# A change to a kernel

A Trainium2 kernel in raw Bass. Each change is traced through the code before it is run; then its result is given, and at the end why.

## The inputs

From the reference program:

~~~python
kernel_name = 'mk_adj_ffn_d1_adj_r2_10da6a'
_drawn_inputs = setup_inputs
def setup_inputs(seed: int=0):
    np.random.seed(seed)
    _w = jnp.asarray
    def _rec_inputs():
        import jax
        import jax.numpy as jnp
        _gk = jax.random.key(seed)
        x = -0.0002928 + 1 * jax.random.normal(jax.random.fold_in(_gk, 1), (128, 64, 128), jnp.float32)
        _a = jax.random.bernoulli(jax.random.fold_in(_gk, 2), 0.125, (64, 64))
        _a = jnp.logical_or(_a, jnp.swapaxes(_a, -1, -2))
        _a = jnp.logical_or(_a, jnp.eye(64, dtype=bool))
        adj = _a.astype(jnp.int32)
        return (x, adj)
    x, adj = _rec_inputs()
    def _L0_gnn_setup():
        import jax, jax.numpy as jnp
        import numpy as np
        ALPHA = 0.2
        key = jax.random.key(seed)
        k1, k2, k3, k4 = jax.random.split(key, 4)
        B, N, Din, Dout = (8, 1024, 128, 128)
        h = jax.random.normal(k1, (B, N, Din), dtype=jnp.float32)
        adj = jax.random.randint(k2, (N, N), 0, 2, dtype=jnp.int32)
        w_bound = float(np.sqrt(6.0 / (Din + Dout)))
        a_bound = float(np.sqrt(6.0 / (2 * Dout + 1)))
        W = jax.random.uniform(k3, (Din, Dout), dtype=jnp.float32, minval=-w_bound, maxval=w_bound)
        a = jax.random.uniform(k4, (2 * Dout, 1), dtype=jnp.float32, minval=-a_bound, maxval=a_bound)
        return {'h': h, 'adj': adj, 'W': W, 'a': a}
    _L0_gnn_all = _L0_gnn_setup()
    _L0_gnn_in = {k: v for k, v in _L0_gnn_all.items() if k in ('W', 'a')}
    del _L0_gnn_all
    def _L0_ffn_setup():
        import jax, jax.numpy as jnp
        import numpy as np
        B, S, D, H, E, K = (8, 4096, 128, 512, 8, 2)
        key = jax.random.key(seed)
        ks = jax.random.split(key, 7)
        s_in = 1.0 / np.sqrt(D)
        s_hid = 1.0 / np.sqrt(H)
        return {'x': jax.random.normal(ks[0], (B, S, D), dtype=jnp.float32), 'Wg': jax.random.uniform(ks[1], (E, D), jnp.float32, -s_in, s_in), 'bg': jax.random.uniform(ks[2], (E,), jnp.float32, -s_in, s_in), 'W1': jax.random.uniform(ks[3], (E, H, D), jnp.float32, -s_in, s_in), 'b1': jax.random.uniform(ks[4], (E, H), jnp.float32, -s_in, s_in), 'W2': jax.random.uniform(ks[5], (E, D, H), jnp.float32, -s_hid, s_hid), 'b2': jax.random.uniform(ks[6], (E, D), jnp.float32, -s_hid, s_hid)}
    _L0_ffn_all = _L0_ffn_setup()
    _L0_ffn_in = {k: v for k, v in _L0_ffn_all.items() if k in ('Wg', 'bg', 'W1', 'b1', 'W2', 'b2')}
    del _L0_ffn_all
    return {'x': x, 'adj': adj, 'L0_gnn_W': _L0_gnn_in['W'], 'L0_gnn_a': _L0_gnn_in['a'], 'L0_ffn_Wg': _L0_ffn_in['Wg'], 'L0_ffn_bg': _L0_ffn_in['bg'], 'L0_ffn_W1': _L0_ffn_in['W1'], 'L0_ffn_b1': _L0_ffn_in['b1'], 'L0_ffn_W2': _L0_ffn_in['W2'], 'L0_ffn_b2': _L0_ffn_in['b2']}
def setup_inputs(seed=0):
    import zlib
    import numpy as np
    out = dict(_drawn_inputs(seed))
    spreads = {}
    factors = {'L0_ffn_b1': 4.006, 'L0_ffn_b2': 3.186}
    for name, (base, spread) in spreads.items():
        noise = np.random.default_rng([zlib.crc32(name.encode()), seed]).standard_normal(out[name].shape)
        drawn = base * np.exp(spread * noise) if base else spread * noise
        out[name] = jnp.asarray(drawn.astype(out[name].dtype))
    for name, factor in factors.items():
        out[name] = (out[name] * factor).astype(out[name].dtype)
    return out
~~~

## The kernel

This version passes the check below. Parts that the changes do not touch are left out, as marked.

~~~python
import concourse.bass as bass
from concourse import mybir
from contextlib import ExitStack
F32 = mybir.dt.float32
F32R = mybir.dt.float32r
BF16 = mybir.dt.bfloat16
I32 = mybir.dt.int32
U32 = mybir.dt.uint32
ALU = mybir.AluOpType
ACT = mybir.ActivationFunctionType
AX = mybir.AxisListType.X
P = 128
NODES = 64
TOKENS = 128 * NODES
D = 128
H = 512
E = 8
SUB = 4
GROUP = SUB * P
GROUPS = TOKENS // GROUP
# ... lines 21 to 23 left out
CAP = TOKENS + GROUP
EPS = 1e-5
SLOPE = 0.2
AHEAD = 4
BATCHES = [slice(0, 1), slice(1, AHEAD)]
BATCH = AHEAD - 1
FULL = TOKENS // GROUP
BUFS = 4
QUADS = 7
POOL_SUMS = 4
PE_SUMS = 7
PE_FIRST = 4
WARM_START, WARM_FIRST = 10, 8
FILL_STEP, FILL_NORM = 3, 8
SURE = 4
SURE_BLOCKS = 2 * SURE
# ... lines 40 to 45 stand in the diff
LEAD = 2
FIRST = 1
HIGH, LOW = 14, 15
C_IDENT = 0
C_BEFORE = C_IDENT + P
C_EXPERT = C_BEFORE + P
C_BASE = C_EXPERT + 2 * SUB * E
C_TOKEN = C_BASE + SUB * E
C_PAD = C_TOKEN + 2 * SUB
C_FULL = C_PAD + SUB
C_END = C_FULL + FULL
def shape_constants(np):
    c = np.zeros((P, C_END), np.float32)
    c[:, C_IDENT:C_IDENT + P] = np.eye(P)
    c[:, C_BEFORE:C_BEFORE + P] = np.triu(np.ones((P, P)), 1)
    c[:, C_EXPERT:C_BASE] = np.tile(np.arange(E), 2 * SUB)
# ... lines 62 to 68 left out
def gnn_moe_kernel(nc, x, adj, w, wt, a, wg_t, bg, w1_t, b1_t, w2_t, b2_t, consts, out):
    ctx = ExitStack()
    with ctx:
# ... lines 72 to 81 left out
        ident = cst[:, C_IDENT:C_IDENT + P]
        expert_no = cst[:, C_EXPERT:C_BASE].rearrange("p (k s e) -> p k s e", k=2, s=SUB)
        ident_b = sb("ident_b", [P, P], BF16)
# ... lines 85 to 91 left out
        w_sb = sb("w_sb", [P, D])
# ... lines 93 to 95 left out
        w_a = sb("w_a", [P, 2, P])
        adj_i = sb("adj_i", [P, P], I32)
        mask_b = sb("mask_b", [P, SUB, P], BF16)
# ... lines 99 to 109 left out
        x_all = sb("x_all", [P, GROUPS, SUB, D])
        bn1 = sb("bn1", [P, BATCH, SUB, 6])
        mv1 = sb("mv1", [P, AHEAD, SUB, 2])
        var1 = sb("var1", [P, AHEAD, SUB])
        rstd1 = sb("rstd1", [P, AHEAD, SUB])
        bn3 = sb("bn3", [P, SUB, 6])
# ... lines 116 to 125 left out
        xn1 = sb("xn1", [P, SUB, D])
        xn1_t = sb("xn1_t", [P, GROUP])
        z = sb("z", [P, SUB, P])
        wh = sb("wh", [P, SUB, D])
        score = sb("score", [P, SUB, P])
        neg_max = sb("neg_max", [P, SUB])
        prob = sb("prob", [P, SUB, P])
        psum_row = sb("psum_row", [P, SUB])
        prob_t = sb("prob_t", [P, SUB, P])
        inv_sum = sb("inv_sum", [P, SUB])
# ... lines 136 to 152 left out
        rank = sb("rank", [P, SUB, E])
# ... lines 154 to 184 left out
        bank = [ctx.enter_context(nc.psum_tensor(f"bank{n}", [P, 512], F32)) for n in range(8)]
        ps_t1, ps_z, ps_wh, ps_tp, ps_av, ps_t3, ps_route, ps_setup = bank
        ps_gate, ps_rank, ps_count = ps_route[:, 0:SUB * E], ps_setup[:, 0:SUB * E], ps_setup[:, 64:64 + E]
# ... lines 188 to 190 left out
        c_w = sem("c_w")
# ... lines 192 to 208 left out
        wa_ok = sem("wa_ok")
        mask_ok = sem("mask_ok")
# ... lines 211 to 220 left out
        rstd1_ok = sem("rstd1_ok")
# ... lines 222 to 229 left out
        xn1_ok = sem("xn1_ok")
        xn1_ps = sem("xn1_ps")
        xn1_t_ok = sem("xn1_t_ok")
        z_ps = sem("z_ps")
        wh_ps = sem("wh_ps")
        z_ok = sem("z_ok")
        wh_ok = sem("wh_ok")
        score_ok = sem("score_ok")
        neg_ok = sem("neg_ok")
        exp_ok = sem("exp_ok")
# ... lines 240 to 242 left out
        inv_ok = sem("inv_ok")
        hrelu_ok = sem("hrelu_ok")
        hexp_ok = sem("hexp_ok")
# ... lines 246 to 249 left out
        xn2_t_ok = sem("xn2_t_ok")
# ... lines 251 to 305 left out
        x_in = [sem(f"x_in{n}") for n in range(LOADS)]
        rows_out = [sem(f"rows_out{q}") for q in range(2)]
        scattered = [sem(f"scattered{b}") for b in range(BUFS)]
        def tiles(ap):
            return ap[:, :].rearrange("p (t j) -> p t j", t=SUB)
        def later(n):
            return not isinstance(n, int) or n > 0
# ... lines 313 to 342 left out
        def _(sp):
            sp.dma_start(a_sb[:, :], a).then_inc(c_a, 16)
            sp.dma_start(cst[:, :], consts).then_inc(c_cst, 16)
            sp.dma_start(x_all[:, 0, :, :], x_groups[0]).then_inc(x_in[0], 16)
# ... lines 347 to 350 left out
            sp.dma_start(w_sb[:, :], w).then_inc(c_w, 16)
            sp.dma_start(x_all[:, 1, :, :], x_groups[1]).then_inc(x_in[1], 16)
            sp.dma_start(wg_sb[:, :], wg_t).then_inc(c_wg, 16)
            sp.dma_start(bg_sb[:, :], bg.partition_broadcast(P)).then_inc(c_bg, 16)
            for g in range(2, LOADS):
                sp.dma_start(x_all[:, g, :, :], x_groups[g]).then_inc(x_in[g], 16)
            with sp.Fori(1, GROUPS // LOADS) as m:
                for n in range(LOADS):
                    sp.wait_ge(x_in[n], 16 * m)
                    sp.dma_start(x_all[:, bass.ds(LOADS * m + n, 1), :, :],
                                 x_groups[bass.ds(LOADS * m + n, 1)].rearrange("g p s d -> p g s d")).then_inc(x_in[n], 16)
# ... lines 362 to 418 left out
        def _(pool):
# ... lines 420 to 426 left out
            for n in range(LOADS):
                pool.wait_ge(x_in[n], 16 * (GROUPS // LOADS))
# ... lines 429 to 432 left out
            def step(t, groups, q, m):
                gr = groups[4]
                if gr is not None:
# ... lines 436 to 445 left out
            def send_rows(i, b, landings=()):
                pool.wait_ge(ys_ok, i + (FIRST + 2))
                pool.sem_inc(stood, 1)
                for t in range(SUB):
                    if t == SUB // 2 and landings:
                        for of, sent in landings:
                            pool.wait_ge(scattered[of], sent * (16 * SUB))
# ... lines 453 to 456 left out
            def pool_sum(g):
                pool.wait_ge(moe_got[g], 16)
                x2 = x_all[:, g, :, :].rearrange("p s d -> p (s d)")
# ... lines 460 to 481 left out
        def _(act):
            nc.scalar.preload_act_table_set("natural_log_exp_and_others")
            act.wait_ge(c_cst, 16)
            nc.scalar.copy(act_scratch[:, :], cst[:, 0:1]).then_inc(yb_ok, FIRST)
            def high_halves(e):
                act.wait_ge(c_w1, 16)
                act.wait_ge(c_w2, 16)
                nc.scalar.copy(w1_hi[:, bass.ds(e, 1), :].rearrange("p e h -> p (e h)"),
                               w1_raw[:, bass.ds(e, 1), :].rearrange("p e h -> p (e h)"))
                nc.scalar.copy(w2_hi[:, bass.ds(e, 1), :, :].rearrange("p e c d -> p (e c d)"),
                               w2_raw[:, bass.ds(e, 1), :, :].rearrange("p e c d -> p (e c d)")).then_inc(hi_ok, 1)
            act.wait_ge(wa_ps, 1)
            nc.scalar.copy(w_a[:, :, :], ps_setup[:, 0:2 * P].rearrange("p (k j) -> p k j", k=2)).then_inc(wa_ok, 1)
            def first_root(b):
                n = BATCHES[b].stop - BATCHES[b].start
                act.wait_ge(var1_ok, b + 1)
                if b > 0:
                    act.wait_ge(rstd1_ok, b)
# ... lines 500 to 502 left out
            def gap_exp(gl):
                act.wait_ge(gap_ok, gl + 1)
                nc.scalar.activation(gap_e[:, :], gap[:, :], ACT.Exp).then_inc(gape_ok, 1)
            def softmax_exp(g1):
                act.wait_ge(neg_ok, g1 + 1)
                if later(g1):
                    act.wait_ge(prob_ps, g1)
                for j in range(SUB):
                    nc.scalar.activation(prob[:, j, :], score[:, j, :], ACT.Exp, bias=neg_max[:, j:j + 1],
                                         accum_out=psum_row[:, j:j + 1]).then_inc(exp_ok, 1)
            def turned_prob(g1):
                act.wait_ge(prob_ps, g1 + 1)
                if later(g1):
                    act.wait_ge(av_ps, g1)
                nc.scalar.copy(prob_t[:, :, :], tiles(ps_tp)).then_inc(prob_t_ok, 1)
            def second_root(gx):
                act.wait_ge(var2_ok, gx + 1)
                n = norms(gx)
                nc.scalar.activation(log2_v[:, 0:n, :], var2[:, 0:n, :], ACT.Ln).then_inc(log2_ok, 1)
                act.wait_ge(log2_ok, gx + 1)
                nc.scalar.activation(root2[:, 0:n, :], log2_v[:, 0:n, :], ACT.Exp, scale=-0.5).then_inc(root2_ok, 1)
            def elu_relu(g1):
                act.wait_ge(av_ps, g1 + 1)
                act.wait_ge(inv_ok, g1 + 1)
                if later(g1):
                    act.wait_ge(u_ok, g1)
                for j in range(SUB):
                    last = nc.scalar.activation(hrelu[:, j, :], tiles(ps_av)[:, j, :], ACT.Relu, scale=inv_sum[:, j:j + 1])
                last.then_inc(hrelu_ok, 1)
            def elu_exp(g1):
                for j in range(SUB):
                    last = nc.scalar.activation(hexp[:, j, :], tiles(ps_av)[:, j, :], ACT.Exp, scale=inv_sum[:, j:j + 1])
                last.then_inc(hexp_ok, 1)
            def second_norm(gx, q):
                act.wait_ge(shift_ok, gx + 1)
                if later(gx - 1):
                    act.wait_ge(rowx_ok, 32 * (gx - 1))
                for j in range(SUB):
                    nc.scalar.activation(xn2[q][:, j, :], x_all[:, bass.ds(gx, 1), j, :].rearrange("p g d -> p (g d)"), ACT.Identity, bias=shift[:, j:j + 1],
                                         scale=rstds[:, bass.ds(gx, 1), 0, j]).then_inc(xn2_ok, 1)
            def turned_norm(gx):
                act.wait_ge(xn2_ps, gx + 1)
# ... lines 545 to 552 stand in the diff
                    softmax_exp(g1)
                if isinstance(t, int) and 0 <= t - HIGH < 2:
                    high_halves(t - HIGH)
                if g1 is not None:
                    turned_prob(g1)
                if gx is not None:
                    second_root(gx)
                if g0 is not None:
                    act.wait_ge(xn1_ps, g0 + 1)
                    if later(g0):
                        act.wait_ge(wh_ps, g0)
                    nc.scalar.copy(xn1_t[:, :], ps_t1[:, :]).then_inc(xn1_t_ok, 1)
                if gl is not None:
                    gap_exp(gl)
                if g1 is not None:
                    elu_relu(g1)
                    elu_exp(g1)
                if g0 is not None:
                    act.wait_ge(z_ps, g0 + 1)
                    if later(g0):
                        act.wait_ge(score_ok, g0)
                    nc.scalar.copy(z[:, :, :], tiles(ps_z)).then_inc(z_ok, 1)
                if gx is not None:
                    second_norm(gx, q)
                if g0 is not None:
                    act.wait_ge(wh_ps, g0 + 1)
                    nc.scalar.copy(wh[:, :, :], tiles(ps_wh)).then_inc(wh_ok, 1)
                if gx is not None:
                    turned_norm(gx)
                if isinstance(t, int) and t + 1 < len(BATCHES):
                    first_root(t + 1)
            def round_x(i):
                act.wait_ge(xs_ps, i + FIRST + 1)
                nc.scalar.copy(xh[:, :], ps_x[:, :]).then_inc(xh_ok, 1)
# ... lines 587 to 597 left out
            def drain():
                last = GROUPS - 1
                softmax_exp(last)
                turned_prob(last)
                second_root(last - 1)
                gap_exp(last - 2)
                elu_relu(last)
                round_x(0)
                elu_exp(last)
                second_norm(last - 1, 0)
# ... lines 608 to 613 left out
                turned_norm(last - 1)
                hidden(0, 0, 1)
                second_root(last)
                hidden(0, 0, 2)
                gap_exp(last - 1)
# ... lines 619 to 621 left out
                second_norm(last, 1)
                turned_norm(last)
# ... lines 624 to 626 left out
                gap_exp(last)
# ... lines 628 to 667 left out
            for g in range(GROUPS):
                act.wait_ge(final_ok, g + 1)
                act.dma_start(out_groups[g], x_all[:, g, :, :]).then_inc(out_ok, 16)
            act.wait_ge(out_ok, 16 * GROUPS)
        @block.vector
        def _(dve):
# ... lines 674 to 697 left out
            last.then_inc(mask_ok, 1)
            def first_stats(b):
                for g in range(BATCHES[b].start, BATCHES[b].stop):
                    dve.wait_ge(x_in[g % LOADS], 16 * (g // LOADS + 1))
# ... lines 702 to 710 left out
                nc.vector.tensor_scalar(var1[:, BATCHES[b], :], mv1[:, BATCHES[b], :, 1], EPS, None, ALU.add).then_inc(var1_ok, 1)
            def first_rstd(b):
                n = BATCHES[b].stop - BATCHES[b].start
                dve.wait_ge(root1_ok, b + 1)
                nc.vector.tensor_tensor(square[:, 0:n, :], root[:, 0:n, :], root[:, 0:n, :], ALU.mult).then_inc(square1_ok, 1)
# ... lines 716 to 719 left out
                nc.vector.scalar_tensor_tensor(rstd1[:, BATCHES[b], :], square[:, 0:n, :], 1.5, root[:, 0:n, :], ALU.add, ALU.mult
                                               ).then_inc(rstd1_ok, 1)
# ... lines 722 to 734 left out
            def add_bases(gr):
                dve.wait_ge(rank_ok, gr + 1)
                nc.vector.tensor_tensor(slot_p[:, :, :, :], chosen[:, :, :, :],
                                        rank[:, None, :, :].to_broadcast([P, 2, SUB, E]), ALU.mult
# ... lines 739 to 743 left out
            def write_slots(gr, q, m):
                dve.wait_ge(slotp_ok, gr + 1)
                if later(m - 2):
                    dve.wait_ge(rows_out[q], 16 * 2 * SUB * (m - 2))
                with nc.allow_low_precision(reason="one term of a sum is a slot's number, the others are zero"):
                    nc.vector.tensor_reduce(slot_i[q][:, :], slot_p[:, :, :, :].rearrange("p k t e -> p (k t) e"),
                                            AX, ALU.add).then_inc(slot_ok, 1)
            def elu_sum(gx):
                dve.wait_ge(hrelu_ok, gx + 1)
                dve.wait_ge(hexp_ok, gx + 1)
                nc.vector.scalar_tensor_tensor(u[:, :, :], hrelu[:, :, :], 1.0, hexp[:, :, :], ALU.add, ALU.min
                                               ).then_inc(u_ok, 1)
            def residual(gx):
                dve.wait_ge(u_ok, gx + 1)
                nc.vector.scalar_tensor_tensor(x_all[:, bass.ds(gx, 1), :, :].rearrange("p g s d -> p (g s) d"),
                                               u[:, :, :], -1.0,
                                               x_all[:, bass.ds(gx, 1), :, :].rearrange("p g s d -> p (g s) d"),
                                               ALU.add, ALU.add).then_inc(x2_ok, 1)
            def second_stats(gx):
                dve.wait_ge(x2_ok, gx + 1)
                dve.sem_inc(met, 1)
                for j in range(SUB):
                    last = nc.vector.bn_stats(bn2[:, j, :], x_all[:, bass.ds(gx, 1), j, :].rearrange("p g d -> p (g d)"))
                last.then_inc(stats2_ok, 1)
            def next_tokens(gl):
                if later(gl):
                    dve.wait_ge(rowid_ok, gl)
                    dve.wait_ge(token_ok, gl)
                nc.vector.tensor_scalar(token_f[:, :, :], token_f[:, :, :], float(GROUP), None, ALU.add).then_inc(token_ok, 1)
            def second_var(gx):
                dve.wait_ge(stats2_ok, gx + 1)
                dve.sem_inc(met, 1)
                for j in range(SUB):
                    last = nc.vector.bn_aggr(mv2[:, j, :], bn2[:, j, :])
                if norms(gx) > 1:
                    for j in range(SUB):
                        last = nc.vector.bn_aggr(mv3[:, j, :], bn3[:, j, :])
                last.then_inc(aggr2_ok, 1)
                dve.wait_ge(aggr2_ok, gx + 1)
                last = nc.vector.tensor_scalar(var2[:, 0, :], mv2[:, :, 1], EPS, None, ALU.add)
                if norms(gx) > 1:
                    last = nc.vector.tensor_scalar(var2[:, 1, :], mv3[:, :, 1], EPS, None, ALU.add)
                last.then_inc(var2_ok, 1)
                if norms(gx) > 1:
                    nc.vector.tensor_copy(mean1[:, bass.ds(gx + AHEAD, 1), :].rearrange("p g s -> p (g s)"), mv3[:, :, 0]
                                          ).then_inc(mean1_ok, 1)
            def choose(gl):
                if not later(gl):
                    dve.wait_ge(c_bg, 16)
                dve.wait_ge(gate_ps, gl + 1)
                gate = ps_gate_late if isinstance(gl, int) and gl >= GROUPS - 2 else ps_gate
                nc.vector.tensor_tensor(logit[:, :, :], gate.rearrange("p (t e) -> p t e", t=SUB),
                                        bg_sb[:, None, :].to_broadcast([P, SUB, E]), ALU.add).then_inc(logit_ok, 1)
                dve.wait_ge(logit_ok, gl + 1)
                dve.sem_inc(met, 1)
                for j in range(SUB):
                    last = nc.vector.max(top[:, j, :], logit[:, j, :])
                last.then_inc(top_ok, 1)
                dve.wait_ge(top_ok, gl + 1)
                nc.vector.tensor_tensor(gap[:, :], top[:, :, 1], top[:, :, 0], ALU.subtract).then_inc(gap_ok, 1)
                for j in range(SUB):
                    last = nc.vector.max_index(top_i[:, j, :], top[:, j, :], logit[:, j, :])
                last.then_inc(topi_ok, 1)
                dve.wait_ge(topi_ok, gl + 1)
                nc.vector.tensor_copy(top_f[:, :, :], top_i[:, :, 0:2].rearrange("p t k -> p k t")).then_inc(topf_ok, 1)
                dve.wait_ge(topf_ok, gl + 1)
                nc.vector.tensor_tensor(chosen[:, :, :, :], expert_no,
                                        top_f[:, :, :, None].to_broadcast([P, 2, SUB, E]), ALU.is_equal
                                        ).then_inc(chosen_ok, 1)
                if later(gl):
                    dve.wait_ge(rowid_ok, gl)
                nc.vector.tensor_tensor(above[:, :], top_f[:, 0, :], top_f[:, 1, :], ALU.is_gt).then_inc(above_ok, 1)
            def choose_both(gl):
                dve.wait_ge(chosen_ok, gl + 1)
                if later(gl):
                    dve.wait_ge(rank_ps, gl)
                nc.vector.tensor_tensor(chosen_b[:, :, :], chosen[:, 0, :, :], chosen[:, 1, :, :], ALU.add
                                        ).then_inc(chosenb_ok, 1)
            def newton_1(gx):
                dve.wait_ge(root2_ok, gx + 1)
                n = norms(gx)
                nc.vector.tensor_tensor(square2[:, 0:n, :], root2[:, 0:n, :], root2[:, 0:n, :], ALU.mult).then_inc(square2_ok, 1)
            def newton_2(gx):
                n = norms(gx)
                dve.wait_ge(square2_ok, 2 * gx + 1)
                nc.vector.scalar_tensor_tensor(square2[:, 0:n, :], square2[:, 0:n, :], -0.5, var2[:, 0:n, :], ALU.mult, ALU.mult
                                               ).then_inc(square2_ok, 1)
            def newton_3(gx):
                n = norms(gx)
                dve.wait_ge(square2_ok, 2 * gx + 2)
                if later(gx):
                    dve.wait_ge(xn2_ok, SUB * gx)
                nc.vector.scalar_tensor_tensor(rstds[:, bass.ds(gx, 1), 0:n, :].rearrange("p g k s -> p (g k) s"), square2[:, 0:n, :],
                                               1.5, root2[:, 0:n, :], ALU.add, ALU.mult).then_inc(rstd2_ok, 1)
            def second_shift(gx):
                dve.wait_ge(rstd2_ok, gx + 1)
                nc.vector.scalar_tensor_tensor(shift[:, :], mv2[:, :, 0], -1.0,
                                               rstds[:, bass.ds(gx, 1), 0, :].rearrange("p g s -> p (g s)"), ALU.mult, ALU.mult
                                               ).then_inc(shift_ok, 1)
            def gap_sum(gl):
                dve.wait_ge(gape_ok, gl + 1)
                nc.vector.tensor_scalar(gap_1[:, :], gap_e[:, :], 1.0, None, ALU.add).then_inc(gap1_ok, 1)
            def first_weight(gl, q, m):
                if later(m + (q - 2)):
                    dve.wait_ge(rows_out[1 - q], 16 * 2 * SUB * (m + (q - 2)))
                dve.wait_ge(gap1_ok, gl + 1)
                nc.vector.reciprocal(rows[1 - q][:, 0, :, WEIGHT], gap_1[:, :]).then_inc(p1_ok, 1)
            def second_weight(gl, q):
                dve.wait_ge(p1_ok, gl + 1)
                nc.vector.tensor_tensor(rows[1 - q][:, 1, :, WEIGHT], gap_e[:, :], rows[1 - q][:, 0, :, WEIGHT], ALU.mult
                                        ).then_inc(p2_ok, 1)
            def row_ids(gl, q):
                dve.wait_ge(token_ok, gl + 1)
                dve.wait_ge(above_ok, gl + 1)
                nc.vector.scalar_tensor_tensor(rows[1 - q][:, 0, :, ID].bitcast(I32), above[:, :], float(TOKENS), token_f[:, 0, :],
# ... lines 859 to 866 stand in the diff
                    add_counts(gr)
                    add_bases(gr)
                    write_slots(gr, q, m)
                if gx is not None and norms(gx) > 1:
                    of = gx + AHEAD
                    dve.wait_ge(x_in[of % LOADS], 16 * (of // LOADS + 1))
                    for j in range(SUB):
                        nc.vector.bn_stats(bn3[:, j, :], x_all[:, bass.ds(gx + AHEAD, 1), j, :].rearrange("p g d -> p (g d)"))
                if gx is not None:
                    elu_sum(gx)
                if g1 is not None:
                    dve.wait_ge(z_ok, g1 + 1)
                    nc.vector.scalar_tensor_tensor(score[:, :, :], z[:, :, :], SLOPE, z[:, :, :], ALU.mult, ALU.max
                                                   ).then_inc(score_ok, 1)
                if g1 is not None:
                    dve.wait_ge(score_ok, g1 + 1)
                    nc.vector.tensor_reduce(neg_max[:, :], score[:, :, :], AX, ALU.max, negate=True).then_inc(neg_ok, 1)
                if gx is not None:
                    residual(gx)
                    second_stats(gx)
                if g0 is not None:
                    if isinstance(t, int) and t < len(BATCHES):
                        first_rstd(t)
                    if isinstance(g0, int) and g0 < AHEAD:
                        dve.wait_ge(rstd1_ok, 1 + (g0 >= BATCHES[1].start))
                        rstd_of, mean_of = rstd1[:, g0:g0 + 1, :], mv1[:, g0:g0 + 1, :, 0]
                    else:
                        dve.wait_ge(rstd2_ok, g0 - AHEAD + 1)
                        dve.wait_ge(mean1_ok, g0 - AHEAD + 1)
                        rstd_of, mean_of = rstds[:, bass.ds(g0 - AHEAD, 1), 1, :], mean1[:, bass.ds(g0, 1), :]
                    if later(g0):
                        dve.wait_ge(xn1_ps, g0)
                    for j in range(SUB):
                        nc.vector.tensor_scalar(xn1[:, j, :], x_all[:, bass.ds(g0, 1), j, :].rearrange("p g d -> p (g d)"),
                                                mean_of[:, :, j], rstd_of[:, :, j],
                                                ALU.subtract, ALU.mult
                                                ).then_inc(xn1_ok, 1)
                if gl is not None:
                    next_tokens(gl)
                if gx is not None:
                    second_var(gx)
                if gl is not None:
                    choose(gl)
                if g1 is not None:
                    dve.wait_ge(exp_ok, SUB * g1 + SUB)
                    if later(g1):
                        dve.wait_ge(hexp_ok, g1)
                    nc.vector.reciprocal(inv_sum[:, :], psum_row[:, :]).then_inc(inv_ok, 1)
                if gl is not None:
                    choose_both(gl)
                if gx is not None:
                    newton_1(gx)
                if gl is not None:
                    gap_sum(gl)
                if gx is not None:
                    newton_2(gx)
                if gl is not None:
                    first_weight(gl, q, m)
                if gx is not None:
                    newton_3(gx)
                if gl is not None:
                    second_weight(gl, q)
                if gx is not None:
                    second_shift(gx)
                if gl is not None:
                    row_ids(gl, q)
# ... lines 933 to 936 left out
            def low_halves(e):
                dve.wait_ge(hi_ok, e + 1)
                for lo, raw, hi in ((w1_lo[:, bass.ds(e, 1), :], w1_raw[:, bass.ds(e, 1), :], w1_hi[:, bass.ds(e, 1), :]),
                                    (w2_lo[:, bass.ds(e, 1), :, :], w2_raw[:, bass.ds(e, 1), :, :],
                                     w2_hi[:, bass.ds(e, 1), :, :])):
                    flat = "p e h -> p (e h)" if raw is not None and len(raw.shape) == 3 else "p e c d -> p (e c d)"
                    last = nc.vector.tensor_tensor(lo.rearrange(flat), raw.rearrange(flat), hi.rearrange(flat).bitcast(F32),
                                                   ALU.subtract)
                last.then_inc(lo_ok, 1)
            def low_x(i):
                dve.wait_ge(xh_ok, i + 1)
                nc.vector.tensor_tensor(xl[:, :], ps_x[:, :], xh[:, :].bitcast(F32), ALU.subtract).then_inc(xl_ok, 1)
# ... lines 949 to 952 left out
            def weigh(i, b, sent):
# ... lines 954 to 956 left out
                if later(sent):
                    dve.wait_ge(scattered[b], sent * (16 * SUB))
                nc.vector.tensor_tensor(ys[b][:, :, :], tiles(ps_yt), meta[:, bass.ds(kept, 1), :, 0].rearrange("p n t -> p (n t)")
                                        [:, :, None].to_broadcast([P, SUB, D]), ALU.mult)
                nc.vector.tensor_copy(ysi[b][:, :], meta[:, bass.ds(kept, 1), :, 1].rearrange("p n t -> p (n t)").bitcast(I32)
                                      ).then_inc(ys_ok, 1)
            def halve(i, c):
# ... lines 964 to 972 left out
                nc.vector.tensor_tensor(hl[:, c, :], hr[c], hh[:, c, :].bitcast(F32), ALU.subtract
# ... lines 974 to 988 left out
            def block_table():
                dve.wait_ge(count_ok, GROUPS)
                nc.vector.tensor_scalar(blocks_i[:, :], count_f[:, GROUPS, :], 0.5 * GROUP - 0.5, 1.0 / GROUP, ALU.add, ALU.mult
# ... lines 992 to 994 left out
                nc.vector.tensor_tensor(blocks_r[:, :], blocks_i[:, :], sure[:, :], ALU.subtract).then_inc(blocks_ok, 1)
# ... lines 996 to 998 left out
                nc.vector.tensor_tensor_scan(until_f[:, :], ones8[:, :], blocks_m[:, :], float(SURE_BLOCKS), ALU.mult, ALU.add).then_inc(blocks_ok, 1)
                dve.wait_ge(blocks_ok, 4)
                nc.vector.tensor_copy(until_i[:, 0:E], until_f[:, :]).then_inc(table_ok, 1)
            def drain():
# ... lines 1003 to 1045 left out
                first_weight(last, 1 - q, (t + 1) // 2)
                second_weight(last, 1 - q)
                row_ids(last, 1 - q)
# ... lines 1049 to 1056 left out
            nc.vector.tensor_scalar(until_i[:, E:E + 1], until_f[:, E - 1:E], 0.5, 0.75 - FULL, ALU.mult, ALU.add
# ... lines 1058 to 1061 left out
            nc.vector.scalar_tensor_tensor(blocks_f[:, 0:1], pairs_f[:, :], -2.0, until_f[:, E - 1:E], ALU.mult, ALU.add
                                           ).then_inc(blocks_ok, 1)
            dve.wait_ge(blocks_ok, 7)
            nc.vector.tensor_scalar(until_i[:, E + 1:E + 2], blocks_f[:, 0:1], float(BUFS * QUADS + 1), None, ALU.subtract
                                    ).then_inc(pairs_ok, 1)
            nc.vector.tensor_scalar(late_f[:, :, :], count_f[:, 2:GROUPS:2, E - 2:E], float(GROUP - 1), 1.0 / GROUP, ALU.add, ALU.mult
                                    ).then_inc(late_ok, 1)
            dve.wait_ge(late_ok, 1)
            nc.vector.tensor_scalar(late_i[:, :, :], late_f[:, :, :], 0.5 - 0.5 / GROUP, None, ALU.subtract).then_inc(late_ok, 1)
# ... lines 1071 to 1088 left out
            def low_sum(g):
                dve.wait_ge(moe_got[g], 16)
                x2 = x_all[:, g, :, :].rearrange("p s d -> p (s d)")
# ... lines 1092 to 1097 left out
            for g in range(GROUPS):
                dve.wait_ge(moe_got1[g], 16)
                x2 = x_all[:, g, :, :].rearrange("p s d -> p (s d)")
# ... lines 1101 to 1110 left out
        def _(pe):
            def warm(n):
                for _ in range(n):
                    nc.tensor.matmul(tiles(ps_tp), ones_b[:, :], ones_b[:, None, :].to_broadcast([P, SUB, P]), start=True, stop=True)
# ... lines 1115 to 1122 left out
            def fill(tile, n):
                for _ in range(n):
                    nc.tensor.matmul(tiles(tile), ident_b[:, :], mask_b[:, :, :], start=True, stop=True)
            def prob_turns(g1):
                if later(g1):
                    pe.wait_ge(prob_t_ok, g1)
                fill(ps_tp, FILL_STEP)
                for j in range(SUB):
                    pe.wait_ge(exp_ok, SUB * g1 + (j + 1))
                    last = nc.tensor.transpose(tiles(ps_tp)[:, j, :], prob[:, j, :], ident)
                last.then_inc(prob_ps, 1)
            def attend(g1):
                pe.wait_ge(prob_t_ok, g1 + 1)
                pe.wait_ge(wh_ok, g1 + 1)
                if later(g1):
                    pe.wait_ge(hexp_ok, g1)
                for j in range(SUB):
                    last = nc.tensor.matmul(tiles(ps_av)[:, j, :], prob_t[:, j, :], wh[:, j, :], start=True, stop=True)
                last.then_inc(av_ps, 1)
            def rank(gl):
                pe.wait_ge(chosenb_ok, gl + 1)
                if later(gl):
                    pe.wait_ge(count_ok, gl)
                nc.tensor.matmul(ps_rank, before_b[:, :], chosen_b[:, :, :], start=True, stop=False)
                for j in range(SUB - 1):
                    nc.tensor.matmul(ps_rank[:, (j + 1) * E:SUB * E].rearrange("p (t e) -> p t e", e=E), ones_b[:, :],
                                     chosen_b[:, j:j + 1, :].to_broadcast([P, SUB - 1 - j, E]), start=False, stop=False)
                for j in range(SUB):
                    last = nc.tensor.matmul(ps_count, ones_b[:, :], chosen_b[:, j, :], start=False, stop=j == SUB - 1)
                last.then_inc(rank_ps, 1)
            def norm_turns(gx, q):
                for j in range(SUB):
                    pe.wait_ge(xn2_ok, SUB * gx + (j + 1))
                    last = nc.tensor.transpose(tiles(ps_t3)[:, j, :], xn2[q][:, j, :], ident)
                last.then_inc(xn2_ps, 1)
            def gates(gx, tile):
                pe.wait_ge(xn2_t_ok, gx + 1)
                if later(gx):
                    pe.wait_ge(logit_ok, gx)
                else:
                    pe.wait_ge(c_wg, 16)
                for j in range(SUB):
# ... lines 1165 to 1207 stand in the diff
                    fill(ps_t3, FILL_NORM)
                    norm_turns(gx, q)
                    gates(gx, ps_gate)
            def transpose_x(i):
                pe.wait_ge(xs_in, 16 * (i + 1))
                for t in range(SUB):
                    last = nc.tensor.transpose(ps_x[:, t * P:(t + 1) * P], xs[:, t, 0:D], ident)
                last.then_inc(xs_ps, 1)
            def transpose_y(i):
                pe.wait_ge(yb_ok, i + (FIRST + 1))
                pe.wait_ge(ys_ok, i + (1 + FIRST))
                for t in range(SUB):
                    last = nc.tensor.transpose(ps_yt[:, t * D:(t + 1) * D], yb[:, t * P:(t + 1) * P], ident)
                last.then_inc(yt_ps, 1)
            def hidden(i, e, c):
# ... lines 1223 to 1249 left out
            def drain():
                last = GROUPS - 1
                prob_turns(last)
                attend(last)
                pe.wait_ge(xn1_t_ok, GROUPS)
                transpose_x(0)
                rank(last - 2)
                pe.wait_ge(lo_ok, 1)
                pe.wait_ge(z_ok, GROUPS)
                hidden(0, 0, 0)
                hidden(0, 0, 1)
                pe.wait_ge(xn2_t_ok, last - 1)
                norm_turns(last - 1, 0)
                hidden(0, 0, 2)
                pe.wait_ge(hexp_ok, GROUPS)
                hidden(0, 0, 3)
                pe.wait_ge(count_ok, last - 1)
                gates(last - 1, ps_gate_late)
                transpose_x(1)
                result(0, 0, 0)
                rank(last - 1)
                result(0, 0, 1)
                norm_turns(last, 1)
                result(0, 0, 2)
                pe.wait_ge(count_ok, last)
                gates(last, ps_gate_late)
# ... lines 1276 to 1278 left out
                rank(last)
# ... lines 1280 to 1300 left out
            for g in pe_groups:
                tile = sum_banks[g - PE_FIRST][:, :]
                pe.wait_ge(moe_got[g], 16)
                nc.tensor.matmul(tile, ident, x_all[:, g, :, :].rearrange("p s d -> p (s d)"), start=True, stop=False)
                nc.tensor.matmul(tile, ident, moe_in(0, g), start=False, stop=True).then_inc(pe_sum_ok, 1)
# ... lines 1306 to 1333 left out
~~~

## The check

Each version is built for the chip and then run in the instruction-level simulator with its race detector on. The run must end, and the outputs must be finite and agree with the reference within bounds. A version can fail by a data race, a semaphore race, a deadlock, NaN or inf, wrong values, a read of memory that it has not written, or a refusal by the build. The simulator fills memory that was never written with NaN and refuses most reads of bytes that still belong to an earlier tile. The race detector takes semaphore waits and drains, with what follows from them, as order. Queue order serves between TensorE's matmuls and transposes, except in the row-tile case below; on another engine it does not order a compute instruction's write after an earlier compute instruction's read, whatever the distance. It also counts as data races, when nothing orders them, two engines on one PSUM bank and 32-partition quadrant, reads included; two matmuls from different row tiles of one tiling mode into one bank and quadrant; and two Pool instructions in which different Q7 cores both read or both write the same 16 partitions, the cores being counted from each operand's start partition. A wait on an engine's compute instruction covers its earlier compute instructions. Most reads of SBUF or PSUM bytes last written under another tensor's name are refused, padding included.

## Change 1, to the kernel above

~~~diff
--- before.py
+++ after.py
@@ -40,6 +40,7 @@
 SURE_GROUPS = 11
 MOST_BLOCKS = TOKENS * 2 // GROUP + 2 * E
 STAGES = 5
+FILLING = range(2, 4)
 MASKED = -1e30
 META = 4
 LOADS = 4
@@ -545,8 +546,37 @@
                 if later(gx):
                     act.wait_ge(gate_ps, gx)
                 nc.scalar.copy(xn2_t[:, :], ps_t3[:, :]).then_inc(xn2_t_ok, 1)
+            def turned_first(g0):
+                act.wait_ge(xn1_ps, g0 + 1)
+                if later(g0):
+                    act.wait_ge(wh_ps, g0)
+                nc.scalar.copy(xn1_t[:, :], ps_t1[:, :]).then_inc(xn1_t_ok, 1)
+            def turned_z(g0):
+                act.wait_ge(z_ps, g0 + 1)
+                if later(g0):
+                    act.wait_ge(score_ok, g0)
+                nc.scalar.copy(z[:, :, :], tiles(ps_z)).then_inc(z_ok, 1)
+            def turned_wh(g0):
+                act.wait_ge(wh_ps, g0 + 1)
+                nc.scalar.copy(wh[:, :, :], tiles(ps_wh)).then_inc(wh_ok, 1)
+            def filling_step(g0, g1, gx, gl, q):
+                turned_first(g0)
+                second_root(gx)
+                if gl is not None:
+                    gap_exp(gl)
+                softmax_exp(g1)
+                second_norm(gx, q)
+                turned_prob(g1)
+                turned_norm(gx)
+                elu_relu(g1)
+                elu_exp(g1)
+                turned_z(g0)
+                turned_wh(g0)
             def step(t, groups, q, m):
                 g0, g1, gx, gl, _ = groups
+                if t in FILLING:
+                    filling_step(g0, g1, gx, gl, q)
+                    return
                 if isinstance(t, int) and t == 0:
                     first_root(0)
                 if g1 is not None:
@@ -859,8 +889,51 @@
                                                ALU.mult, ALU.add)
                 nc.vector.scalar_tensor_tensor(rows[1 - q][:, 1, :, ID].bitcast(I32), above[:, :], -float(TOKENS), token_f[:, 1, :],
                                                ALU.mult, ALU.add).then_inc(rowid_ok, 1)
+            def first_norm(g0):
+                dve.wait_ge(rstd1_ok, 2)
+                dve.wait_ge(xn1_ps, g0)
+                for j in range(SUB):
+                    nc.vector.tensor_scalar(xn1[:, j, :], x_all[:, g0, j, :], mv1[:, g0, j, 0:1], rstd1[:, g0, j:j + 1],
+                                            ALU.subtract, ALU.mult).then_inc(xn1_ok, 1)
+            def filling_step(g0, g1, gx, gl, q, m):
+                if gl is not None:
+                    choose(gl)
+                    choose_both(gl)
+                first_norm(g0)
+                elu_sum(gx)
+                residual(gx)
+                second_stats(gx)
+                of = gx + AHEAD
+                dve.wait_ge(x_in[of % LOADS], 16 * (of // LOADS + 1))
+                for j in range(SUB):
+                    nc.vector.bn_stats(bn3[:, j, :], x_all[:, of, j, :])
+                if gl is not None:
+                    next_tokens(gl)
+                second_var(gx)
+                dve.wait_ge(z_ok, g1 + 1)
+                nc.vector.scalar_tensor_tensor(score[:, :, :], z[:, :, :], SLOPE, z[:, :, :], ALU.mult, ALU.max
+                                               ).then_inc(score_ok, 1)
+                newton_1(gx)
+                dve.wait_ge(score_ok, g1 + 1)
+                nc.vector.tensor_reduce(neg_max[:, :], score[:, :, :], AX, ALU.max, negate=True).then_inc(neg_ok, 1)
+                newton_2(gx)
+                if gl is not None:
+                    gap_sum(gl)
+                newton_3(gx)
+                if gl is not None:
+                    first_weight(gl, q, m)
+                second_shift(gx)
+                if gl is not None:
+                    second_weight(gl, q)
+                    row_ids(gl, q)
+                dve.wait_ge(exp_ok, SUB * g1 + SUB)
+                dve.wait_ge(hexp_ok, g1)
+                nc.vector.reciprocal(inv_sum[:, :], psum_row[:, :]).then_inc(inv_ok, 1)
             def step(t, groups, q, m):
                 g0, g1, gx, gl, gr = groups
+                if t in FILLING:
+                    filling_step(g0, g1, gx, gl, q, m)
+                    return
                 if isinstance(t, int) and t == 0:
                     first_stats(0)
                 if gr is not None:
@@ -1165,43 +1238,63 @@
                     last = nc.tensor.matmul(tile[:, j * E:(j + 1) * E], xn2_t[:, j * P:(j + 1) * P], wg_sb[:, :],
                                             start=True, stop=True)
                 last.then_inc(gate_ps, 1)
+            def norm_turn(g0):
+                if later(g0):
+                    pe.wait_ge(xn1_t_ok, g0)
+                for j in range(SUB):
+                    pe.wait_ge(xn1_ok, SUB * g0 + (j + 1))
+                    last = nc.tensor.transpose(tiles(ps_t1)[:, j, :], xn1[:, j, :], ident)
+                last.then_inc(xn1_ps, 1)
+            def pair_scores(g0):
+                pe.wait_ge(xn1_t_ok, g0 + 1)
+                if later(g0):
+                    pe.wait_ge(z_ok, g0)
+                else:
+                    pe.wait_ge(wa_ok, 1)
+                    pe.wait_ge(mask_ok, 1)
+                nc.tensor.matmul(ps_z[:, :], ident_b[:, :], mask_b[:, :, :], start=True, stop=False)
+                nc.tensor.matmul(ps_z[:, :], w_a[:, 1, :], xn1_t[:, :], start=False, stop=False)
+                for j in range(SUB):
+                    last = nc.tensor.matmul(tiles(ps_z)[:, j, :], xn1_t[:, j * P:(j + 1) * P], w_a[:, 0, :],
+                                            start=False, stop=j == SUB - 1)
+                last.then_inc(z_ps, 1)
+            def projection(g0):
+                if later(g0):
+                    pe.wait_ge(wh_ok, g0)
+                else:
+                    pe.wait_ge(c_w, 16)
+                for j in range(SUB):
+                    last = nc.tensor.matmul(tiles(ps_wh)[:, j, :], xn1_t[:, j * P:(j + 1) * P], w_sb[:, :],
+                                            start=True, stop=True)
+                last.then_inc(wh_ps, 1)
+            def filling_step(g0, g1, gx, gl, q):
+                norm_turn(g0)
+                if gl is not None:
+                    rank(gl)
+                pair_scores(g0)
+                prob_turns(g1)
+                if later(gx):
+                    pe.wait_ge(xn2_t_ok, gx)
+                norm_turns(gx, q)
+                attend(g1)
+                gates(gx, ps_gate)
+                projection(g0)
             def step(t, groups, q, m):
                 g0, g1, gx, gl, _ = groups
+                if t in FILLING:
+                    filling_step(g0, g1, gx, gl, q)
+                    return
                 if g1 is not None:
                     prob_turns(g1)
                 if g0 is not None:
-                    if later(g0):
-                        pe.wait_ge(xn1_t_ok, g0)
-                    for j in range(SUB):
-                        pe.wait_ge(xn1_ok, SUB * g0 + (j + 1))
-                        last = nc.tensor.transpose(tiles(ps_t1)[:, j, :], xn1[:, j, :], ident)
-                    last.then_inc(xn1_ps, 1)
+                    norm_turn(g0)
                 if g1 is not None:
                     attend(g1)
                 if gl is not None:
                     rank(gl)
                 if g0 is not None:
-                    pe.wait_ge(xn1_t_ok, g0 + 1)
-                    if later(g0):
-                        pe.wait_ge(z_ok, g0)
-                    else:
-                        pe.wait_ge(wa_ok, 1)
-                        pe.wait_ge(mask_ok, 1)
-                    nc.tensor.matmul(ps_z[:, :], ident_b[:, :], mask_b[:, :, :], start=True, stop=False)
-                    nc.tensor.matmul(ps_z[:, :], w_a[:, 1, :], xn1_t[:, :], start=False, stop=False)
-                    for j in range(SUB):
-                        last = nc.tensor.matmul(tiles(ps_z)[:, j, :], xn1_t[:, j * P:(j + 1) * P], w_a[:, 0, :],
-                                                start=False, stop=j == SUB - 1)
-                    last.then_inc(z_ps, 1)
-                if g0 is not None:
-                    if later(g0):
-                        pe.wait_ge(wh_ok, g0)
-                    else:
-                        pe.wait_ge(c_w, 16)
-                    for j in range(SUB):
-                        last = nc.tensor.matmul(tiles(ps_wh)[:, j, :], xn1_t[:, j * P:(j + 1) * P], w_sb[:, :],
-                                                start=True, stop=True)
-                    last.then_inc(wh_ps, 1)
+                    pair_scores(g0)
+                    projection(g0)
                 if gx is not None:
                     if later(gx):
                         pe.wait_ge(xn2_t_ok, gx)
~~~

### Trace

1. Hunks in order.
- Constants: adds `FILLING = range(2, 4)`.
- ACT: adds `turned_first`, `turned_z`, `turned_wh` and `filling_step`. They touch `xn1_t`, `z`, `wh`, `prob`, `psum_row`, `xn2`, `hrelu`, `hexp` and banks `ps_t1`, `ps_z`, `ps_wh`, `ps_tp`, `ps_av`, `ps_t3`.
- DVE: adds `first_norm` and `filling_step`. It moves the `bn3` statistics, score, `neg_max`, `inv_sum` and `choose_both`. Semaphores include `xn1_ok`, `u_ok`, `stats2_ok`, `aggr2_ok`, `neg_ok` and `inv_ok`.
- PE: factors out `norm_turn`, `pair_scores` and `projection`, and adds `filling_step`. That step drops `fill(ps_t3, FILL_NORM)` and moves `projection` last.

2. Group numbers. The drain uses `softmax_exp(last)`, `second_root(last - 1)` and `gap_exp(last - 2)`, so g1 = t-1, gx = t-2, gl = t-3. GROUPS is 8192/512 = 16. Step 2 has g0=2, g1=1, gx=0 and gl None. Step 3 has g0=3, g1=2, gx=1, gl=0 and no gr, so the missing slot work has nothing to do. How `t` is passed in the looped steps is in left-out lines, so `t in FILLING` on a register value is not settled here.

3. Can step 2 deadlock?
- DVE: `first_norm(2)` needs `xn1_ps` 2 and `rstd1_ok` 2, both from steps 0 and 1. `elu_sum(0)` needs `hexp_ok` 1 from ACT step 1.
- PE: `norm_turn(2)` raises `xn1_ps` to 3.
- ACT: `turned_first(2)` also needs `wh_ps` 2, from step 1, and gives `xn1_t_ok` 3. `second_root(0)` needs `var2_ok` 1, which DVE produces before its first wait on `root2_ok`.
- DVE then makes score 1, `newton_1(0)`, `neg_ok` 2 and the rest up to `shift_ok` 1, and waits for `exp_ok` 8.
- ACT gives those exponentials and then `second_norm(0)`.
- PE runs `pair_scores(2)`, `prob_turns(1)` and `norm_turns(0)`. ACT's `turned_prob(1)` needs `prob_ps` 2 and `av_ps` 1, then `turned_norm(0)` follows.
- `attend(1)` needs `prob_t_ok` 2, `wh_ok` 2 and `hexp_ok` 1. `elu_relu(1)` then needs `av_ps` 2, `inv_ok` 2 and `u_ok` 1, all reached.
- `gates(0)` and `projection(2)` finish PE, then `turned_wh(2)` finishes ACT. No cycle.

4. Step 3 adds gl=0. `choose(0)` waits for `gate_ps` 1, from PE step 2. `rank(0)` waits for `chosenb_ok` 1, which DVE issues before `first_norm(3)`. `gap_exp(0)` follows `second_root(1)`, whose `var2_ok` 2 does not depend on the gap. `gap_sum(0)` stands after `newton_1(1)`, which waits for that same root. This closes as well.

5. Cross-engine reuse. Does `turned_first(3)` overwrite `xn1_t` under `projection(2)`? It waits for `wh_ps` 3. Does `turned_wh(2)` overwrite `wh` under `attend(1)`? ACT passed `av_ps` 2 in `elu_relu(1)`. Does `turned_z(2)` overwrite `z` under score 1? `score_ok` 2 is required. `psum_row` for group 2 is written after ACT passed `inv_ok` 2. `inv_sum` for group 1 waits for `hexp_ok` 1. Each buffer has its wait.

6. PSUM banks. `pair_scores(2)` writes `ps_z` after `z_ok` 2. `projection(2)` writes `ps_wh` after `wh_ok` 2. `norm_turn(2)` writes `ps_t1` after `xn1_t_ok` 2. `attend(1)` writes `ps_av` after `hexp_ok` 1. The second `norm_turns` has `pe.wait_ge(xn2_t_ok, gx)` before it. Removing the fill only removes dummy writes that the transposes would overwrite.

7. DVE write after its own read. `second_var(1)` overwrites `mv2`, which `second_shift(0)` read. In step 3 `choose(0)` waited for `gate_ps` 1, which follows `xn2_t_ok`, `xn2_ok` and `shift_ok` 1. That chain also covers `var2`. `u` in step 3 follows the step 2 wait on `x2_ok` 1. `bn3` in step 3 follows `aggr2_ok` 1, whose increment comes after the last `mv3` aggregation.

8. DVE read after its own write: `bn3`. Before the change the `bn3` statistics stood ahead of `elu_sum` and `second_stats`. The latter ends in `last.then_inc(stats2_ok, 1)`, so `second_var`'s `dve.wait_ge(stats2_ok, gx + 1)` also covered the earlier `bn3` writes.

In `filling_step` the order is `second_stats(gx)`, the `x_in` wait, and then four `nc.vector.bn_stats(bn3[:, j, :], x_all[:, of, j, :])` with no increment. In step 2 gx=0 and of=4, and the data wait is `x_in[0]` at 32. `second_var(0)` follows and waits for `stats2_ok` 1, raised by the `bn2` instruction issued before any `bn3` write.

9. Does another wait stand between? After the `bn3` writes step 2 has only that `stats2_ok` wait and `dve.sem_inc(met, 1)`. The latter is a bare increment, neither a drain nor a wait. Four `bn_aggr(mv2...)` follow, then `nc.vector.bn_aggr(mv3[:, j, :], bn3[:, j, :])`. Groups 4 and 5 need this result, since the ordinary step takes `rstds` at `g0 - AHEAD`, so `norms(gx) > 1` holds for gx 0 and 1.

In step 3 `next_tokens(0)` stands between. With gl=0 its guarded waits are skipped, and its own `token_ok` increment is not waited on until `row_ids`. Nothing there closes the gap.

10. Would distance save it? Seven DVE instructions lie between each `bn3` write and its read. The Trainium skill's VectorE page says the drain between operations does not make a same-engine read after write safe. It measured that one intervening operation removes the stale read on silicon. The check, however, grants queue order to TensorE and otherwise counts waits and drains. The kernel itself waits on distant producers, such as `above_ok` in `row_ids`. Values would probably be right, yet the pair remains unordered.

11. Operands. `mv1[:, g0, j, 0:1]` and `rstd1[:, g0, j:j + 1]` are [P, 1] scalars, both F32, written by batch 1 for groups 2 and 3. `x_all[:, of, j, :]` is [P, 128] for integer `of`, loaded under the right semaphore count. No illegal shape.

12. Weighing. Deadlock, bank sharing and cross-engine reuse all close. What remains is the `bn3` write followed by the `bn_aggr` read on DVE in steps 2 and 3, where the only nearby wait is met by an increment issued before the write. It is present on every run of step 2. The forecast is a data race on `bn3` in SBUF.

Verdict before the run: it fails with a data race (chance of passing: 10 in 100).

### Result

The version failed with a data race.

~~~text
RaceCondition: Single-core race (core 0)
READ(bn3) without proper synchronization with prior op WRITE(bn3) which is DVE instruction #82, but this READ is only synchronized with DVE instructions through #81.
Prior Instruction I-2860 : DVE BNStats wait:S[x_in0]>=32 out=[dt.float32@bn3_set:[[24, 128], [1, 6]]] in=[dt.float32@x_all_set+2048:[[8192, 128], [1, 128]]] 
Current Instruction I-2870 : DVE BNStatsAggregate out=[dt.float32@mv3_set:[[8, 128], [1, 2]]] in=[dt.float32@bn3_set:[[24, 128], [1, 6]]] 
~~~

## Trying a fix

Steps 8 and 9 found this fault. I-2860 is the step 2 write of `bn3` from group 4, under `x_in0` at 32. I-2870 reads it into `mv3`, synchronized only through DVE instruction #81, one short of write #82. The slip covers step 3 too; `stats2_ok` must be raised after these writes.

~~~diff
--- before.py
+++ after.py
@@ -903,9 +903,9 @@
                 elu_sum(gx)
                 residual(gx)
-                second_stats(gx)
                 of = gx + AHEAD
                 dve.wait_ge(x_in[of % LOADS], 16 * (of // LOADS + 1))
                 for j in range(SUB):
                     nc.vector.bn_stats(bn3[:, j, :], x_all[:, of, j, :])
+                second_stats(gx)
                 if gl is not None:
                     next_tokens(gl)
~~~

With the `bn3` writes ahead of `second_stats`, its `stats2_ok` increment comes after them, and the wait in `second_var` covers all four in both filling steps. Rewriting `bn3` in step 3 still follows the `aggr2_ok` wait. The earlier `x_in` wait depends on loads that wait for nothing from DVE, so no cycle arises, and no count changes. The remaining risk is a fault the first one hid, in the reordered steps or in left-out lines; the printed waits close on a recount. Chance of passing: 83 in 100.

The patched version passed the check.

The run confirms that the new order passes with no second fault hidden behind the race; the patched version was not run on a chip. The patch cures the fault with no new wait or semaphore. It places the `bn2` statistics behind the `x_in` wait too. Another mend would give the last `bn3` write its own increment, with a wait before the `mv3` aggregations.

## Why change 1 failed

A wait covers only the instructions issued up to the increment that meets it, and queue order on DVE does not order a read after a write. Both come from the check and the message. Before the change, `step` ran the `bn3` loop ahead of `second_stats`, so `stats2_ok` covered it.

On a chip, harm is unlikely (not run). The Trainium skill's VectorE page measured stale same-engine reads between consecutive operations and found that one intervening operation removes them. At least seven lie between here. That is a measurement, not a guarantee of order.

The trace in hindsight. The forecast was right, and steps 8 and 9 decided it.

One count in step 10 is false for step 3: "Seven DVE instructions lie between each `bn3` write and its read". Seven holds in step 2 (3 - j writes, four `mv2` aggregations, j `mv3` aggregations). In step 3 `next_tokens(0)` adds one, giving eight.

Step 2 left the looped steps' `t` open because those lines are left out. The patched version passed with the same `t in FILLING`, which settles that for the check, as it does the deadlock and reuse questions of steps 3 to 7.

To carry over. When a reordering on an engine other than TensorE moves instructions that have no increment of their own, find the later instruction whose increment used to cover them. Then check that some wait ahead of the consumer is still met by an increment on a compute instruction or a drain issued after them, or, for a consumer on the same engine, that a drain stands between.
